# A change to a kernel

A Trainium2 kernel in Tile. Each change is traced through the code before it is run; then its result is given, and at the end why.

## The inputs

From the reference program:

~~~python
kernel_name = 'mk_conv_seq_d1_conv_nchw512_10f044'
def setup_inputs(seed: int = 0):
    np.random.seed(seed)
    _w = jnp.asarray
    def _rec_inputs():
        import jax
        import jax.numpy as jnp
        _gk = jax.random.key(seed)
        x = 7.22e-05 + 1 * jax.random.normal(jax.random.fold_in(_gk, 1), (16, 512, 32, 32), jnp.float32)
        return x
    x = _rec_inputs()
    def _L0_conv_setup():
        import jax, jax.numpy as jnp
        import numpy as np
        NUM_HEADS = 4
        NUM_GROUPS = 8
        EPS = 1e-05
        key = jax.random.key(seed)
        ks = jax.random.split(key, 4)
        b, c, h, w = (16, 512, 32, 32)
        x = jax.random.normal(ks[0], (b, c, h, w), dtype=jnp.float32)
        norm_gamma = jnp.ones((c,), dtype=jnp.float32)
        norm_beta = jnp.zeros((c,), dtype=jnp.float32)
        qkv_w = jax.random.normal(ks[1], (3 * c, c), dtype=jnp.float32) * c ** (-0.5)
        qkv_b = jnp.zeros((3 * c,), dtype=jnp.float32)
        proj_w = jax.random.normal(ks[2], (c, c), dtype=jnp.float32) * c ** (-0.5)
        proj_b = jnp.zeros((c,), dtype=jnp.float32)
        return {'x': x, 'norm_gamma': norm_gamma, 'norm_beta': norm_beta, 'qkv_w': qkv_w, 'qkv_b': qkv_b, 'proj_w': proj_w, 'proj_b': proj_b}
    _L0_conv_all = _L0_conv_setup()
    _L0_conv_in = {k: v for k, v in _L0_conv_all.items() if k in ('norm_gamma', 'norm_beta', 'qkv_w', 'qkv_b', 'proj_w', 'proj_b', )}
    del _L0_conv_all
    return {
        "x": x,
        "L0_conv_norm_gamma": _L0_conv_in["norm_gamma"],
        "L0_conv_norm_beta": _L0_conv_in["norm_beta"],
        "L0_conv_qkv_w": _L0_conv_in["qkv_w"],
        "L0_conv_qkv_b": _L0_conv_in["qkv_b"],
        "L0_conv_proj_w": _L0_conv_in["proj_w"],
        "L0_conv_proj_b": _L0_conv_in["proj_b"],
    }
~~~

## The kernel

This version passes the check below. Parts that the changes do not touch are left out, as marked.

~~~python
import heapq
import math
from contextlib import ExitStack, nullcontext
import concourse.bass as bass
import concourse.tile as tile
from concourse import mybir
from concourse.bass import ds, ts
from concourse.masks import make_identity
from concourse._compat import with_exitstack
F32 = mybir.dt.float32
F32R = mybir.dt.float32r
I32 = mybir.dt.int32
AF = mybir.ActivationFunctionType
ALU = mybir.AluOpType
AX = mybir.AxisListType
P = 128
HEADS = 4
GROUPS = 8
EPS = 1e-5
BLK = 32
HALF = 512
C12 = 4096.0
DOWN = 1.0 - 2.0**-13
UP = 1.0 + 1.0 / C12
SEED = -C12 / (C12 + 1.0)
LIMIT = 1e20
def plain(t):
    return t.bitcast(F32)
class Norm:
    def __init__(self, nc, gn, ps, avg, neghalf, gamma, beta, ncc, n, tags=("acc", "acc")):
        self.tags = tags
        self.nc, self.gn, self.ps, self.avg, self.neghalf = nc, gn, ps, avg, neghalf
        self.gamma, self.beta, self.ncc, self.n = gamma, beta, ncc, n
        self.pin = lambda ins: ins
    def chunk(self, mv, x, c):
        for step in self.chunk_steps(mv, x, c):
            step()
    def chunk_steps(self, mv, x, c):
        nc = self.nc
        st = self.gn.tile([P, self.n // HALF, 6], F32, tag="st", name="st")
        def half(h):
            return nc.vector.bn_stats(st[:, h, :], x[:, ts(h, HALF)])
        def whole():
            return nc.vector.bn_aggr(mv[:, c, :], st.rearrange("p h s -> p (h s)"))
        return [lambda h=h: half(h) for h in range(self.n // HALF)] + [whole]
    def group(self, mv, first=0):
        for step in self.group_steps(mv, first):
            step()
        return self.result
    def group_steps(self, mv, first=0, sign=1.0):
        nc, gn, k = self.nc, self.gn, mv.shape[1]
        t = {}
        def tile_(n):
            t[n] = gn.tile([P, k], F32, tag=n, name=n)
            return t[n]
        def bank(n):
            tag = self.tags[n == "pv"]
            t[n] = self.ps.tile([P, HALF], F32, tag=tag, name=n)[:, :k]
            return t[n]
        def scale():
            ins = nc.vector.tensor_mul(tile_("sc"), t["rstd"], self.gamma[:, first : first + k])
            self.result = t["mu"], t["sc"]
            return ins
        return [
            lambda: nc.tensor.matmul(bank("pm"), self.avg, mv[:, :, 0], start=True, stop=True),
            lambda: nc.vector.tensor_sub(tile_("d"), mv[:, :, 0], t["pm"]),
            lambda: nc.vector.tensor_mul(tile_("d2"), t["d"], t["d"]),
            lambda: nc.vector.tensor_add(tile_("vv"), t["d2"], mv[:, :, 1]),
            lambda: nc.vector.tensor_scalar_mul(tile_("mu"), t["pm"], sign),
            lambda: nc.tensor.matmul(bank("pv"), self.avg, t["vv"], start=True, stop=True),
            lambda: nc.vector.tensor_scalar_add(tile_("ve"), t["pv"], EPS),
            lambda: nc.gpsimd.tensor_tensor(
                tile_("rstd"), t["ve"], self.neghalf[:, :k], ALU.pow
            ),
            scale,
        ]
    def shift(self, mu, sc, first=0):
        nc, k = self.nc, mu.shape[1]
        t = self.gn.tile([P, k], F32, tag="t", name="t")
        self.pin(nc.vector.tensor_mul(t, mu, sc))
        sh = self.gn.tile([P, k], F32, tag="sh", name="sh")
        self.pin(nc.vector.tensor_sub(sh, self.beta[:, first : first + k], t))
        return sh
    def apply(self, xn, x, sc, sh, c, on_scalar):
        i = slice(c, c + 1)
        if on_scalar:
            return self.nc.scalar.activation(
                xn, x, AF.Identity, bias=sh[:, i], scale=sc[:, i]
            )
        return self.nc.vector.tensor_scalar(xn, x, sc[:, i], sh[:, i], ALU.mult, ALU.add)
@with_exitstack
def attention_block(
    ctx: ExitStack,
    tc: tile.TileContext,
    x: bass.AP,
# ... lines 96 to 103 left out
):
    nc = tc.nc
    B, C, N = x.shape
    NCC = C // P
    NH2 = N // HALF
    NB = N // P
    GC = C // GROUPS
    SCALE = 1.0 / math.sqrt(C // HEADS)
    assert C // HEADS == P and P % GC == 0 and GC % 32 == 0 and NCC == 4 and NH2 == 2
    dims = (B, C, N, NCC, NH2, NB, GC, SCALE)
    const = ctx.enter_context(tc.tile_pool(name="const", bufs=1))
    avg = const.tile([P, P], F32, name="avg")
    neghalf = const.tile([P, NCC], F32, name="neghalf")
    gamma_sb = const.tile([P, NCC], F32, name="gamma_sb")
    beta_sb = const.tile([P, NCC], F32, name="beta_sb")
    qkb_sb = const.tile([P, 2 * NCC], F32, name="qkb_sb")
    vb_sb = const.tile([P, NCC], F32, name="vb_sb")
    projb_sb = const.tile([P, NCC], F32, name="projb_sb")
    flag = const.tile([1, 1], I32, name="flag")
# ... lines 123 to 126 left out
    redo = nc.values_load(flag[0:1, 0:1], min_val=0, max_val=1,
                          skip_runtime_bounds_check_because="a comparison's result: 0 or 1")
    with tc.If(redo > 0, label="redo"):
        with ExitStack() as general:
            general_path(general, tc, x, sources, out, consts, dims)
class Job:
    def __init__(self, name, needs, first, second, finish, passes, whole=False):
        self.name, self.needs, self.whole = name, needs, whole
        self.first, self.second, self.finish = first, second, finish
        self.behind, self.hold, self.lets_go, self.over, self.held = None, False, False, False, None
        self.cost = 0.857 * passes if whole else 3 * 0.227 * passes
AHEAD = 2
BANKS = 6
LAG = 4
SPLIT = (1,)
NEGATIVE = (0, 2, 3)
UNITS = tuple((2 * j + half + 2, ("w", j, half)) for j in range(8) for half in range(2)), (
    (4, ("w", 0, 0)), (5, ("w", 0, 1)), (6, ("w", 2, 0)), (7, ("w", 2, 1)),
    (8, ("w", 3, 0)), (9, ("w", 3, 1)), (9, ("d", 1, 0)), (9, ("s", 1, 0)),
    (10, ("d", 1, 1)), (10, ("s", 1, 1)),
    (11, ("w", 4, 0)), (12, ("w", 4, 1)), (13, ("h", 1, 0)), (13, ("h", 1, 1)),
    (14, ("w", 5, 0)), (15, ("w", 5, 1)), (16, ("w", 6, 0)), (17, ("w", 6, 1)),
    (18, ("w", 7, 0)), (19, ("w", 7, 1)),
)
ENDS = [{kind_j for _, kind_j in units[:2]} for units in UNITS], [
    {kind_j for _, kind_j in units[-2:]} for units in UNITS]
SUM_COST = 0.857 - len(SPLIT) / 8 * (0.857 - 3 * 0.227)
ORDERS = ((1, 4, 6, 2, 5, 7, 3), (1, 6, 7, 5, 3, 4, 2))
TOGETHER = ((1,), (6,), (7, 5), (3, 4), (2,))
CHAIN = (1, 6, 5, 3)
BEFORE = {p: (-1.0 / UP) ** i for i, p in enumerate(CHAIN)}
AFTER = {p: (-UP) ** i for i, p in enumerate(CHAIN)}
ADDS_TO = {1: ("c11",), 2: ("c11",), 6: ("c21",), 7: ("c21", "c22"), 4: ("c21",), 5: ("c22",),
           3: ("c12",)}
FACTOR_A = {1: "a11", 2: "a12", 3: "s4", 4: "a22", 5: "s1", 6: "s2", 7: "s3"}
FACTOR_B = {1: "b11", 2: "b21", 3: "b22", 4: "t4", 5: "t1", 6: "t2", 7: "t3"}
SUMS_A = (("s1", "+", "a21", "a22"), ("s2", "-", "s1", "a11"), ("s3", "-", "a11", "a21"),
          ("s4", "-", "a12", "s2"))
SUMS_B = {"t1": ("b12", "b11"), "t2": ("b22", "t1"), "t3": ("b22", "b12"), "t4": ("t2", "b21")}
def fast_path(ctx, tc, x, sources, out, consts, flag, dims):
    nc = tc.nc
    B, C, N, NCC, NH2, NB, GC, SCALE = dims
    gamma, beta, qkv_wT, qk_b, v_b, proj_wT, proj_b = sources
    avg, neghalf, gamma_sb, beta_sb, qkb_sb, vb_sb, projb_sb = consts
    DRAM, PSUM = bass.MemoryType.DRAM, bass.MemoryType.PSUM
    KAPPA = SCALE * UP**3
    KC = NCC // 2
    one = ctx.enter_context(tc.tile_pool(name="one", bufs=1))
    big = ctx.enter_context(tc.tile_pool(name="big", bufs=37))
    lpool = ctx.enter_context(tc.tile_pool(name="l", bufs=1))
    vpool = ctx.enter_context(tc.tile_pool(name="v", bufs=NB - len(SPLIT)))
    wpool = ctx.enter_context(tc.tile_pool(name="w", bufs=6))
    ypool = ctx.enter_context(tc.tile_pool(name="y", bufs=5))
    gn = ctx.enter_context(tc.tile_pool(name="gn", bufs=2))
    dpool = ctx.enter_context(tc.tile_pool(name="rows", bufs=4, space=DRAM))
    kept = ctx.enter_context(tc.tile_pool(name="kept", bufs=1, space=DRAM))
    ps = ctx.enter_context(tc.tile_pool(name="ps", bufs=1, space=PSUM))
    ps_o = ctx.enter_context(tc.tile_pool(name="ps_o", bufs=1, space=PSUM))
    banks_in_turn = list(range(BANKS))
    def new_bank(name, hold=False):
        k = banks_in_turn.pop(0)
        if not hold:
            banks_in_turn.append(k)
        return ps.tile([P, HALF], F32, tag=f"acc{k}", name=name), k
    def let_go(k):
        banks_in_turn.append(k)
    latest = {}
    def pin(ins):
        latest[ins.ins.engine] = tc.keep_in_program_order(ins)
        return ins
    act, dve, pool, sp, pe = nc.scalar, nc.vector, nc.gpsimd, nc.sync, nc.tensor
    def whole_tile(name, dtype=F32):
        return big.tile([P, N], dtype, tag="big", name=name)
    def upper(h, a, on_scalar=False):
        if on_scalar:
            pin(act.mul(h, a, DOWN))
        else:
            pin(dve.tensor_scalar_mul(h, a, DOWN))
    done = set()
    def parts(key, a, side, on_scalar=False):
        t = [whole_tile(f"{'_'.join(map(str, key))}_{i}", F32R) for i in range(3)]
        return t, part_steps(t, a, side, on_scalar, key)
# ... lines 209 to 211 left out
        def last():
            pin(dve.scalar_tensor_tensor(r, sf, -C12, hf, ALU.mult, ALU.add))
            done.add(key)
# ... lines 215 to 226 left out
    for key in ([("qk", p, g) for p in ORDERS[0] for g in range(2)]
                + [(k, i) for k in ("v", "proj") for i in range(NCC)]):
        n = "kept_" + "_".join(map(str, key))
        kept_w[key] = kept.tile([P, 3 * HALF], F32, tag=n, name=n)
    def new_w(b, key):
        t = wpool.tile([P, 3 * HALF], F32R, tag="w", name=f"w_{b}_{'_'.join(map(str, key))}")
        wt[b, key] = [t[:, ts(i, HALF)] for i in range(3)]
        return plain(t)
    def load_w(b, key):
        pin(sp.dma_start(new_w(b, key), kept_w[key]))
        done.add(("w", b, key))
    def load_raw(key, t, eng=None):
        site, m = key
        raw_w[key] = t
        if site == "v":
            pin((eng or sp).dma_start(t, qkv_wT[ts(m, P), 2 * C : 3 * C]))
        else:
            pin((eng or sp).dma_start(
                t.rearrange("p (c n) -> p c n", c=NCC),
                proj_wT.rearrange("(c p) n -> p c n", p=P)[:, :, ts(m, P)],
            ))
        done.add(("raw", key))
    def load_factors(g, eng=None):
        src = qkv_wT.rearrange("(c p) n -> p c n", p=P)
        t = [whole_tile(f"blocks_{g}_{i}") for i in range(4)]
        for i, name in enumerate(("a11", "a12", "a21", "a22", "s1", "s2", "s3", "s4")):
            raw_w[name, g] = t[i // 2][:, ts(i % 2, HALF)]
            if i < 4:
                for w in range(2):
                    m = w * HEADS + 2 * g + i // 2
                    pin((eng or sp).dma_start(
                        raw_w[name, g][:, ts(w, KC * P)].rearrange("p (c n) -> p c n", c=KC),
                        src[:, ds(KC * (i % 2), KC), ts(m, P)],
                    ))
    def factor_sums(g):
        def sum_(to, sign, i, j):
            f = dve.tensor_add if sign == "+" else dve.tensor_sub
            pin(f(raw_w[to, g], raw_w[i, g], raw_w[j, g]))
        def scale(p):
            t = raw_w[FACTOR_A[p], g]
            pin(act.mul(t, t, BEFORE[p]))
        return ([lambda s=s: sum_(*s) for s in SUMS_A]
                + [lambda p=p: scale(p) for p in CHAIN[1:]])
    def make_w(b, key, on_scalar=True):
        full_w[b, key] = new_w(b, key)
        source = (FACTOR_A[key[1]], key[2]) if key[0] == "qk" else key
        return part_steps(wt[b, key], lambda: raw_w[source], "w", on_scalar, ("w", b, key))
    def keep_w(b, key):
        pin(pool.dma_start(kept_w[key], full_w.pop((b, key))))
    begun, in_chain = set(), {}
    raw_b, part_b, qkr, qp, kp, vs, os_, op = {}, {}, {}, {}, {}, {}, {}, {}
    def qk_job(b, p, pair):
        g, w = divmod(pair, 2)
        key, name = ("qk", p, g), FACTOR_B[p]
        def a(k, c):
            return wt[b, key][k][:, ts(w * KC + c, P)]
        def moving(k, c):
            return part_b[b, name][k][:, ts(c, HALF)]
        def first():
            return [(a(1, c), moving(2, c)) for c in range(KC)]
        def second():
            return [(a(k, c), moving(k // 2, c)) for c in range(KC) for k in (0, 2)]
        def finish(bank):
            if (b, w, 2 * g) not in qkr:
                for h in (2 * g, 2 * g + 1):
                    qkr[b, w, h] = whole_tile(f"qk_{b}_{w}_{h}")
            scale = AFTER.get(p, -1.0 if p == 4 else 1.0)
            for name in ADDS_TO[p]:
                row, half = int(name[1]) - 1, int(name[2]) - 1
                c = qkr[b, w, 2 * g + row][:, ts(half, HALF)]
                m = w * HEADS + 2 * g + row
                if (b, pair, name) not in begun:
                    begun.add((b, pair, name))
                    pin(act.activation(c, bank, AF.Identity, bias=qkb2[:, m : m + 1],
                                       scale=scale))
                elif abs(scale) == 1.0:
                    (pin(dve.tensor_add(c, c, bank)) if scale > 0 else
                     pin(dve.tensor_sub(c, c, bank)))
                else:
                    pin(dve.scalar_tensor_tensor(c, bank, scale, c, ALU.mult, ALU.add))
            done.add(("qk", b, p, pair))
        job = Job(("qk", b, p, pair), [("w", b, key), ("xp", b, name)], first, second, finish, KC)
        i = CHAIN.index(p) if p in CHAIN else -1
        if i >= 0:
            job.hold, job.lets_go = True, i == len(CHAIN) - 1
            job.behind = in_chain.get((b, pair))
            in_chain[b, pair] = job
        return job
    def whole_qk_job(b, w, h, half):
        m = w * HEADS + h
        def second():
            return [(raw_w[f"a{h % 2 + 1}{c // KC + 1}", h // 2][:, ts(w * KC + c % KC, P)],
                     x_of(b, c, half)) for c in range(NCC)]
        def finish(bank):
            if half == 0:
                qkr[b, w, h] = whole_tile(f"qk_{b}_{w}_{h}")
            pin(act.activation(qkr[b, w, h][:, ts(half, HALF)], bank, AF.Identity,
                               bias=qkb2[:, m : m + 1], scale=1.0 / UP))
            done.add(("qkw", b, w, h, half))
        return Job(("qkw", b, w, h, half), [("xn", b, c, half) for c in range(NCC)], None, second,
                   finish, NCC, True)
    again = {}
    def load_again(b, m, half):
        t = again[b, m, half] = ypool.tile([P, HALF], F32, tag="y", name=f"y_{b}_{m}_{half}")
        pin(pool.dma_start(t, x[b, ts(m, P), ts(half, HALF)]))
    def proj_job(b, m, half):
        i = ts(half, HALF)
        key = ("proj", m)
        def w(k, c):
            return wt[b + 1, key][k][:, ts(c, P)]
        def first():
            return [(w(1, c), op[b, c][2][:, i]) for c in range(NCC)]
        def second():
            return [(w(k, c), op[b, c][k // 2][:, i]) for c in range(NCC) for k in (0, 2)]
        def finish(bank):
            assert ("pb", m) in done
            t = again.pop((b, m, half))
            pin(dve.scalar_tensor_tensor(t, bank, pb2[:, m : m + 1], t, ALU.add, ALU.add))
            pin((sp if b == B - 1 else pool).dma_start(out[b, ts(m, P), i], t))
        return Job(("proj", b, m, half), [("w", b + 1, key)] + [("op", b, c) for c in range(NCC)],
                   first, second, finish, NCC)
    def v_job(b, j):
        whole = b == 0
        def w(k, c):
            return wt[b, ("v", c)][k]
        def block(c):
            return f"b{c // KC + 1}{j // (NB // 2) + 1}"
        i = lambda c: ds(c % KC * HALF + j % (NB // 2) * P, P)
        def first():
            return [(part_b[b, block(c)][2][:, i(c)], w(1, c)) for c in range(NCC)]
        def second():
            if whole:
                return [(raw_b[b, block(c)][:, i(c)], raw_w["v", c]) for c in range(NCC)]
            return [(part_b[b, block(c)][k // 2][:, i(c)], w(k, c))
                    for c in range(NCC) for k in (0, 2)]
        def finish(bank):
            if whole:
                vs[b, j] = (vpool.tile([P, C], F32, tag="vp00" if j in SPLIT else "v",
                                       bufs=1 if j in SPLIT else None, name=f"v_{b}_{j}"))
                pin(act.copy(vs[b, j], bank))
            elif j in SPLIT:
                vp[b, j] = [vpool.tile([P, C], F32R, tag=f"vp{SPLIT.index(j)}{i}", bufs=1,
                                       name=f"vp_{b}_{j}_{i}") for i in range(3)]
                vs[b, j] = whole_tile(f"v_{b}_{j}")[:, :C]
                pin(act.mul(vs[b, j], bank, UP))
                z = start["v", b, NB - 1] - 4
                spread(z, z + 6, part_steps(vp[b, j], lambda: vs[b, j], "w", True, ("vp", b, j)))
            else:
                vs[b, j] = vpool.tile([P, C], F32, tag="v", name=f"v_{b}_{j}")
                pin(act.mul(vs[b, j], bank, -UP if j in NEGATIVE else 1.0))
        half = j // (NB // 2)
        needs = [("xn", b, c, half) for c in range(NCC)] if whole else [
            k for c in range(NCC) for k in (("w", b, ("v", c)), ("xp", b, block(c)))]
        return Job(("v", b, j), needs, first, second, finish, NCC, whole)
    pt, tot, po, ep, vp = {}, {}, {}, {}, {}
    def score_job(b, h, j, half):
        i = ts(half, HALF)
        def finish(bank):
            if half == 0:
                pt[b, h, j] = whole_tile(f"p_{b}_{h}_{j}")
            pin(act.activation(pt[b, h, j][:, i], bank, AF.Exp, scale=KAPPA))
        def first():
            return [(kp[b, h][1][:, ts(j, P)], qp[b, h][2][:, i])]
        def second():
            return [(kp[b, h][k][:, ts(j, P)], qp[b, h][k // 2][:, i]) for k in (0, 2)]
        return Job(("att", b, h, j, half), [("qp", b, h), ("kp", b, h)], first, second, finish, 1)
    def split_exponentials(b, h, j):
        ep[b, h, j], steps = parts(("ep", b, h, j), lambda: pt[b, h, j], "x", True)
        return steps
    def sum_up(b, h, kind, j, half):
        i = ts(half, HALF)
        unit = b, h, kind, j, half
        first, last = (unit[2:] in ends[b > 0] for ends in ENDS)
        if first:
            po[half] = ps_o.tile([P, HALF], F32, tag=f"o{half}", name=f"po_{b}_{h}_{half}")
        def add(w, m, stop=False):
            pin(pe.matmul(po[half], w, m, start=first, stop=stop, skip_group_check=True))
        if kind == "w":
            add(vs[b, j][:, ts(h, P)], pt[b, h, j][:, i], last)
        elif kind == "s":
            pin(act.mul(po[half], po[half], SEED))
        else:
            assert {("ep", b, h, j), ("vp", b, j)} <= done, unit
            for k in (1,) if kind == "d" else (0, 2):
                add(vp[b, j][k][:, ts(h, P)], ep[b, h, j][2 if k == 1 else k // 2][:, i])
        if last:
            if half == 0:
                os_[b, h] = whole_tile(f"o_{b}_{h}")
            pin(act.copy(os_[b, h][:, i], po[half]))
            done.add(("o", b, h, half))
    def running_sum(b, h, j):
        if j == 0:
            return
        t = pt[b, h, j]
        if j == 1:
            tot[b, h] = whole_tile(f"tot_{b}_{h}")
            pin(dve.tensor_add(tot[b, h], pt[b, h, 0], t))
        else:
            pin(dve.tensor_add(tot[b, h], tot[b, h], t))
        if j == NB - 1 and (b, h) != (B - 1, HEADS - 1):
            denominators(b, h)
    spans = one.tile([BLK, B * HEADS], F32, name="spans")
    rinv = {}
    def sums_over_keys(b, h):
        turned = whole_tile(f"tt_{b}_{h}")
        pin(dve.transpose(turned, tot.pop((b, h))))
        part = lpool.tile([P, N // BLK], F32, tag="part", name=f"part_{b}_{h}")
        pin(dve.tensor_reduce(part, turned.rearrange("p (c m) -> p c m", m=BLK), AX.X, ALU.add))
        l = lpool.tile([BLK, 4, BLK], F32, tag="l", name=f"l_{b}_{h}")
        pin(dve.tensor_add(l[:, 0, :], part[ts(0, BLK), :], part[ts(1, BLK), :]))
        pin(dve.tensor_add(l[:, 1, :], part[ts(2, BLK), :], part[ts(3, BLK), :]))
        pin(dve.tensor_add(l[:, 2, :], l[:, 0, :], l[:, 1, :]))
        return l
    def span(b, h, l, r):
        worst = lpool.tile([BLK, BLK], F32, tag="worst", name=f"worst_{b}_{h}")
        i = b * HEADS + h
        pin(dve.scalar_tensor_tensor(
            worst, l, 1.0, r, ALU.mult, ALU.max, accum_out=spans[:, i : i + 1]
        ))
    def denominators(b, h):
        l = sums_over_keys(b, h)
        pin(dve.transpose(l[:, 3, :], l[:, 2, :]))
        r = lpool.tile([BLK, BLK], F32, tag="r", bufs=2, name=f"r_{b}_{h}")
        pin(dve.reciprocal(r, l[:, 3, :]))
        row = dpool.tile([1, N], F32, tag="row", name=f"row_{b}_{h}")
        pin(pool.dma_start(row.rearrange("o (c i) -> (o c) i", i=BLK), r))
        span(b, h, l[:, 3, :], r)
        rinv[b, h] = whole_tile(f"rinv_{b}_{h}")
        pin(pool.dma_start(rinv[b, h], row.to_broadcast((P, N))))
    def divide(b, h):
        o = os_[b, h]
        assert {("o", b, h, 0), ("o", b, h, 1)} <= done
        pin(dve.scalar_tensor_tensor(o, o, UP**2 if b else UP, rinv.pop((b, h)), ALU.mult, ALU.mult))
        done.add(("o", b, h))
    norm = {}
    def x_of(b, c, half):
        return raw_b[b, f"b{c // KC + 1}{half + 1}"][:, ts(c % KC, HALF)]
    def load_x(b, c, half, eng=None):
        name = f"b{c // KC + 1}{half + 1}"
        if (b, name) not in raw_b:
            raw_b[b, name] = whole_tile(f"x_{b}_{name}")
        pin((eng or pool).dma_start(x_of(b, c, half), x[b, ts(c, P), ts(half, HALF)]))
    def chunk_steps(b, c):
        if c == 0:
            norm[b] = gn.tile([P, NCC, 2], F32, tag="mv", name=f"mv_{b}")
        mv = norm[b]
        st = gn.tile([P, NH2, 6], F32, tag="st", name=f"st_{b}_{c}")
        def half(i):
            pin(dve.bn_stats(st[:, i, :], x_of(b, c, i)))
        def both():
            pin(dve.bn_aggr(mv[:, c, :], st.rearrange("p h s -> p (h s)")))
        return [lambda i=i: half(i) for i in range(NH2)] + [both]
    def group_steps(b, k=None):
        k = k or slice(0, NCC)
        n = k.stop - k.start
        t = {}
        def small(name):
            t[name] = gn.tile([P, n], F32, tag=f"{name}{n}", name=f"{name}_{b}_{k.start}")
            return t[name]
        def bank(name, columns):
            a = new_bank(f"{name}_{b}_{k.start}")[0][:, :n]
            t[name] = a
            pin(pe.matmul(a, avg, columns, start=True, stop=True))
        def about():
            mv = norm[b]
            pin(dve.tensor_sub(small("d"), mv[:, k, 0], t["pm"]))
            pin(dve.tensor_mul(small("d2"), t["d"], t["d"]))
            pin(dve.tensor_add(small("vv"), t["d2"], mv[:, k, 1]))
            pin(dve.tensor_copy(small("mu"), t["pm"]))
        def root():
            pin(dve.tensor_scalar_add(small("ve"), t["pv"], EPS))
            pin(pool.tensor_tensor(small("rstd"), t["ve"], neghalf[:, :n], ALU.pow))
        def scale():
            pin(dve.tensor_mul(small("sc"), t["rstd"], gamma_sb[:, k]))
            pin(dve.tensor_mul(small("t"), t["mu"], t["sc"]))
            pin(dve.tensor_sub(small("sh"), beta_sb[:, k], t["t"]))
            for c in range(n):
                norm[b, k.start + c] = t["sc"][:, c : c + 1], t["sh"][:, c : c + 1]
        return [
            lambda: bank("pm", norm[b][:, k, 0]), about, lambda: bank("pv", t["vv"]), root, scale,
        ]
    def normalise(b, c, half, on_scalar=False):
        sc, sh = norm[b, c]
        t = x_of(b, c, half)
        if on_scalar:
            pin(act.activation(t, t, AF.Identity, bias=sh, scale=sc))
        else:
            pin(dve.tensor_scalar(t, t, sc, sh, ALU.mult, ALU.add))
        done.add(("xn", b, c, half))
    def x_sum(b, name):
        i, j = (raw_b[b, k] for k in SUMS_B[name])
        raw_b[b, name] = whole_tile(f"x_{b}_{name}")
        pin(dve.tensor_sub(raw_b[b, name], i, j))
    def x_parts(b, name, on_scalar=False):
        if name[0] == "b":
            row, half = int(name[1]) - 1, int(name[2]) - 1
            assert all(("xn", b, KC * row + c, half) in done for c in range(KC))
        part_b[b, name], steps = parts(("xp", b, name), lambda: raw_b[b, name], "x", on_scalar)
        return steps
    def qk_parts(b, h, on_scalar=False):
        if b == 0 and h < 2:
            assert all(("qkw", b, w, h, i) in done for w in range(2) for i in range(NH2)), (b, h)
        else:
            pairs = [h // 2 * 2 + w for w in range(2)]
            assert all(("qk", b, p, pair) in done for p in ORDERS[b > 0] for pair in pairs), (b, h)
        qp[b, h], first = parts(("qp", b, h), lambda: qkr[b, 0, h], "x", on_scalar)
        kp[b, h], second = parts(("kp", b, h), lambda: qkr[b, 1, h], "w", on_scalar)
        return [s for two in zip(first, second) for s in two]
    def o_parts(b, h, on_scalar=False):
        assert ("o", b, h) in done
        op[b, h], steps = parts(("op", b, h), lambda: os_[b, h], "x", on_scalar)
        return steps
    names = []
    for b in range(B):
        names += [("v", b, j) for j in range(NB)]
        if b == 0:
            names += [("qkw", b, w, h, half)
                      for h in range(2) for w in range(2) for half in range(NH2)]
        if b == 0:
            names += [("qk", b, p, pair) for p in ORDERS[0] for pair in (2, 3)]
        else:
            names += [("qk", b, p, pair) for ps_ in TOGETHER for pair in range(NCC) for p in ps_]
        if b:
            names += [("proj", b - 1, m, half) for m in range(NCC) for half in range(NH2)]
        names += [("att", b, h, j, half)
                  for h in range(HEADS) for j in range(NB) for half in range(NH2)]
    make = {"v": v_job, "qkw": whole_qk_job, "qk": qk_job, "proj": proj_job, "att": score_job}
    jobs = [make[n[0]](*n[1:]) for n in names]
    begins, now = [], 0.0
    for job in jobs:
        begins.append(now)
        now += job.cost + (SUM_COST if job.name[0] == "att" else 0.0)
    begins.append(now)
    start = dict(zip(names, begins))
    needed = {n: begins[max(0, i - AHEAD)] for i, n in enumerate(names)}
    tasks, count = [], [0]
    def at(time, step):
        count[0] += 1
        heapq.heappush(tasks, (time, count[0], step))
    def spread(a, z, steps):
        for i, s in enumerate(steps):
            at(a + (z - a) * i / len(steps), s)
    def lazily(make_steps, n, *args):
        held = []
        def step(i):
            if i == 0:
                held.extend(make_steps(*args))
                assert len(held) == n, (len(held), n)
            held[i]()
        return [lambda i=i: step(i) for i in range(n)]
    def run_tasks(until):
        while tasks and tasks[0][0] <= until:
            heapq.heappop(tasks)[2]()
    def head(b, h):
        if h < HEADS:
            return start["att", b, h, 0, 0]
        return start["v", b + 1, 0] if b + 1 < B else begins[-1]
    FETCH = 9.0
    for n in names:
        kind, b, *rest = n
        due = needed[n] - FETCH
        if kind == "v" and b and rest[0] == 0:
            for c in range(NCC):
                if b == 1:
                    at(due - 30 + 5 * c, lambda c=c: load_raw(("v", c), whole_tile(f"rv_{c}")[:, :HALF]))
                    spread(due - 20 + 5 * c, due - 16 + 5 * c, lazily(make_w, 3, 1, ("v", c)))
                    at(due - 14 + 5 * c, lambda c=c: keep_w(1, ("v", c)))
                else:
                    at(due, lambda b=b, c=c: load_w(b, ("v", c)))
        elif kind == "qk" and b and rest[1] in (0, 2):
            at(due, lambda b=b, p=rest[0], g=rest[1] // 2: load_w(b, ("qk", p, g)))
        elif kind == "proj" and rest[1] == 0:
            key = ("proj", rest[0])
            if b == 0:
                at(due - 14, lambda key=key: load_raw(key, whole_tile(f"rp_{key[1]}")[:, :HALF]))
                at(due - 1, lambda m=rest[0]: projection_bias(m))
                spread(due, due + 2, lazily(make_w, 3, 1, key))
                at(due + 5, lambda key=key: keep_w(1, key))
            else:
                at(due, lambda b=b, key=key: load_w(b + 1, key))
    at(-60, lambda: [load_raw(("v", c), ypool.tile([P, HALF], F32, tag="y", name=f"rv0_{c}"))
                     for c in range(NCC)])
    at(-50, lambda: load_factors(0))
    at(-45, lambda: load_factors(1))
    first_qk = start["qk", 0, ORDERS[0][0], 2]
    need_sum = {4: ("t1", "t2", "t4"), 7: ("t3",)}
    steps, late = [], []
    for i, p in enumerate(ORDERS[0]):
        to = steps if i < 5 else late
        to += [lambda n=n: x_sum(0, n) for n in need_sum.get(p, ())]
        if i == 1:
            to += factor_sums(1)
        to += lazily(x_parts, 3, 0, FACTOR_B[p], True)
        to += lazily(make_w, 3, 0, ("qk", p, 1))
        to.append(lambda p=p: keep_w(0, ("qk", p, 1)))
    spread(-2.0, -1.0, steps[:14])
    spread(11.0, 46.0, steps[14:])
    spread(first_qk - 3, first_qk + 5, late)
    steps = factor_sums(0)
    for i, p in enumerate(ORDERS[0]):
        steps += lazily(make_w, 3, 0, ("qk", p, 0))
        steps.append(lambda p=p: keep_w(0, ("qk", p, 0)))
    spread(22.0, 48.0, steps[:16])
    spread(start["att", 0, 0, 0, 0] + 8, start["att", 0, 3, 0, 0] + 12, steps[16:])
    last_x = {}
    def last_loads():
        t = raw_w["last"] = whole_tile("last_w")[:, :C]
        pin(sp.dma_start(t, proj_wT[ts(HEADS - 1, P), :]))
        for m in range(NCC):
            last_x[m] = whole_tile(f"last_x_{m}")
            pin(pool.dma_start(last_x[m], x[B - 1, ts(m, P), :]))
    for b in range(B):
        if b:
            t0, t1, t2, t3 = (head(b - 1, h) for h in range(HEADS))
            for c in range(NCC):
                for half in range(NH2):
                    at(t0 + 2 + c, lambda c=c, b=b, half=half: load_x(b, c, half))
                u = t0 + 4 * (b == 1) + 3 * c
                spread(u + 12, u + 15, lazily(chunk_steps, 3, b, c))
            u = t1 + 6 * (b == 1)
            for later, s in zip((6, 7, 15, 16, 19), lazily(group_steps, 5, b)):
                at(u + later, s)
            spread(u + 21, u + 27, [lambda b=b, c=c, half=half: normalise(b, c, half)
                                      for c in range(NCC) for half in range(NH2)])
            spread(t2 + 8, t3 + 18, [
                s for n in ("b11", "b21", "b12", "b22") for s in lazily(x_parts, 3, b, n, True)
            ])
            a = head(b - 1, HEADS)
            steps = []
            for n in (("t1", "t2"), ("t3",)):
                steps += [lambda b=b, n=i: x_sum(b, n) for i in n]
                steps += lazily(x_parts, 3, b, n[-1], True)
            spread(a - 4, a + 13, steps + lazily(x_parts, 3, b, "t1", True))
            z = start["qk", b, 7, 0]
            spread(z, z + 6, [lambda b=b: x_sum(b, "t4")] + lazily(x_parts, 3, b, "t4", True))
        if b == 0:
            z = start["qk", b, ORDERS[0][0], 2]
            spread(z + 1, z + 9, lazily(qk_parts, 6, b, 0, True))
            z = start["att", b, 0, 0, 0]
            spread(z + 3, z + 14, lazily(qk_parts, 6, b, 1, True))
        else:
            z = start["qk", b, ORDERS[1][-1], 3] + 3
            spread(z, z + 8, lazily(qk_parts, 6, b, 0, True))
            spread(z + 8, z + 16, lazily(qk_parts, 6, b, 1, True))
        for h in range(2, HEADS):
            spread(head(b, h - 2) + 10, head(b, h - 1) + 4, lazily(qk_parts, 6, b, h, b == 0))
        for h in range(HEADS):
            at(head(b, h + 1) + 12, lambda b=b, h=h: divide(b, h))
        if b == B - 1:
            a = head(b, HEADS - 1)
            for h in range(HEADS - 1):
                spread(a + 2 + 4 * h if h < 2 else a + 13, a + 5 + 4 * h if h < 2 else a + 17,
                       lazily(o_parts, 3, b, h, True))
            at(a - 30, last_loads)
            for m in range(NCC):
                at(a, lambda m=m: load_w(B, ("proj", m)))
        else:
            a = start["qk", b + 1, ORDERS[1][1], 2]
            z = start["proj", b, 0, 0] - 4
            for h in range(HEADS):
                u = a + (z - a) * h / HEADS
                spread(u, u + (z - a) / HEADS, lazily(o_parts, 3, b, h, True))
            for m in range(NCC):
                for half in range(NH2):
                    at(start["proj", b, m, half] - 7,
                       lambda b=b, m=m, half=half: load_again(b, m, half))
    pb2 = one.tile([P, NCC], F32, name="pb2")
    def projection_bias(m):
        a = new_bank(f"pb_{m}")[0][:, :1]
        for c in range(NCC):
            pin(pe.matmul(a, raw_w["proj", m][:, ts(c, P)], vb_sb[:, c : c + 1],
                          start=(c == 0), stop=(c == NCC - 1)))
        pin(dve.tensor_add(pb2[:, m : m + 1], a, projb_sb[:, m : m + 1]))
        done.add(("pb", m))
    qkb2 = one.tile([P, 2 * NCC], F32, name="qkb2")
    def qk_biases():
        pin(dve.tensor_scalar_mul(qkb2, qkb_sb, 1.0 / UP))
    at(3.0, qk_biases)
    primer = one.tile([BLK, 1], F32, name="primer")
    ones = one.tile([BLK, 1], F32, name="ones")
    pin(pool.memset(ones, 1.0))
    for c in range(NCC):
        for half in range(NH2):
            load_x(0, c, half, (sp, act)[half])
    for t, src in ((gamma_sb, gamma), (beta_sb, beta), (qkb_sb, qk_b), (vb_sb, v_b),
                   (projb_sb, proj_b)):
        pin(pool.dma_start(t, src))
    pin(act.activation(primer, ones, AF.Exp))
    pin(dve.memset(avg, 0.0))
    for g in range(P // GC):
        pin(dve.memset(avg[ts(g, GC), ts(g, GC)], 1.0 / GC))
    pin(dve.memset(neghalf, -0.5))
    run_tasks(-5.0)
    first_v = jobs[: NB // 2]
    for job in first_v:
        job.bank = new_bank(f"first_{job.name[2]}")[0]
    stats = [chunk_steps(0, c) for c in range(NCC)]
    groups = [group_steps(0, slice(c, c + 1)) for c in range(NCC)]
    def values(c, some):
        for job in some:
            w, m = job.second()[c]
            pin(pe.matmul(job.bank, w, m, start=(c == 0), stop=(c == NCC - 1)))
    def warm(n):
        for _ in range(n):
            pin(pe.matmul(idle, avg, avg, start=True, stop=True))
    idle = ps_o.tile([P, HALF], F32, tag="o0", name="idle")[:, :P]
    warm(14)
    for s in stats[0]:
        s()
    nothing = lambda: None
    for c in range(NCC):
        more = stats[c + 1] if c + 1 < NCC else [nothing] * 3
        steps, early = groups[c], max(0, c - 2)
        if c < 2:
            fill = [lambda: warm(3 * c), lambda: warm(2 + 5 * c)]
        else:
            fill = [lambda j=j: values(c - 2, first_v[j : j + 1]) for j in range(2)]
        fill[0]()
        steps[0]()
        more[0]()
        steps[1]()
        fill[1]()
        more[1]()
        steps[2]()
        steps[3]()
        more[2]()
        steps[4]()
        for half in range(NH2):
            normalise(0, c, half, True)
        if c >= 2:
            values(c - 2, first_v[2:])
    values(NCC - 2, first_v)
    values(NCC - 1, first_v)
    run_tasks(-1.0)
    for job in first_v:
        job.finish(job.bank)
    def ready(job):
        missing = [k for k in job.needs if k not in done]
        assert not missing, (job.name, missing)
    def emit_first(job):
        name = "acc_" + "_".join(map(str, job.name))
        if job.behind:
            job.bank, job.held = job.behind.bank, job.behind.held
        else:
            job.bank, job.held = new_bank(name, job.hold)
        if job.whole:
            return
        ready(job)
        products = job.first()
        for i, (w, m) in enumerate(products):
            pin(pe.matmul(job.bank, w, m, start=(i == 0 and not job.behind),
                          stop=(i == len(products) - 1), skip_group_check=True))
        pin(act.mul(job.bank, job.bank, SEED))
    def emit_second(job):
        ready(job)
        products = job.second()
        for i, (w, m) in enumerate(products):
            pin(pe.matmul(job.bank, w, m, start=(job.whole and i == 0),
                          stop=(i == len(products) - 1), skip_group_check=True))
        job.finish(job.bank)
        job.over = True
        if job.lets_go:
            let_go(job.held)
    waiting, summing = [], []
    def catch_up(n):
        while waiting and waiting[0][0] <= n:
            sum_up(*waiting.pop(0)[1])
        while summing and summing[0][0] <= n:
            b, h, j = summing.pop(0)[1]
            if b and j in SPLIT:
                for step in split_exponentials(b, h, j):
                    step()
            running_sum(b, h, j)
    emitted = len(first_v)
    run_tasks(begins[emitted])
    for n, job in enumerate(jobs):
        if n < len(first_v):
            continue
        kind = job.name[0]
        ahead = 1 if kind in ("v", "proj") else AHEAD
        while (emitted < len(jobs) and emitted <= n + ahead
               and (jobs[emitted].behind is None or jobs[emitted].behind.over)):
            emit_first(jobs[emitted])
            emitted += 1
        emit_second(job)
        catch_up(n if kind == "att" else n + LAG)
        if kind == "att":
            b, h, j, half = job.name[1:]
            if (j, half) == (0, 0):
# ... lines 816 to 821 left out
    last_w = raw_w["last"]
    catch_up(len(jobs) + LAG)
    h = HEADS - 1
    l = sums_over_keys(b, h)
    every = lpool.tile([P, BLK], F32, tag="part", name="every")
# ... lines 827 to 829 left out
    inv = whole_tile("rinv_last")
    for half in range(NH2):
        i, k = ts(half, HALF), HALF // BLK
        pin(dve.transpose(
# ... lines 834 to 837 left out
    span(b, h, l[:, 2, :], every[:BLK])
    total = lpool.tile([BLK, BLK], F32, tag="total", name="total")
    row = lpool.tile([BLK, BLK], F32, tag="total_row", name="total_row")
    all_ = gn.tile([1, 1], F32, tag="fine", name="fine")
    pin(dve.memset(total, 0.0))
    pin(dve.tensor_reduce(total[:, :1], spans, AX.X, ALU.add))
    pin(dve.transpose(row, total))
    pin(dve.tensor_reduce(all_, row[:1], AX.X, ALU.add))
    pin(dve.tensor_scalar(flag, all_, LIMIT, 0.0, ALU.is_le, ALU.is_equal))
    outputs = [(m, half) for half in range(NH2) for m in range(NCC)]
    banks = {}
    def last_first(m, half):
        n, name = len(banks), f"last_{m}_{half}"
        a = banks[m, half] = (new_bank(name)[0] if n < BANKS else
                              ps_o.tile([P, HALF], F32, tag=f"o{n - BANKS}", name=name))
        for c in range(h):
            pin(pe.matmul(a, wt[B, ("proj", m)][1][:, ts(c, P)],
                          op[b, c][2][:, ts(half, HALF)], start=(c == 0), stop=(c == h - 1),
                          skip_group_check=True))
        pin(act.mul(a, a, SEED))
    def last_second(m, half):
        for c in range(h):
            for k in (0, 2):
                pin(pe.matmul(banks[m, half], wt[B, ("proj", m)][k][:, ts(c, P)],
                              op[b, c][k // 2][:, ts(half, HALF)], start=False, stop=False,
                              skip_group_check=True))
    last_first(*outputs[0])
    for i, (m, half) in enumerate(outputs):
        if i + 1 < len(outputs):
            last_first(*outputs[i + 1])
        last_second(m, half)
    for i, (m, half) in enumerate(outputs):
        a, k = banks[m, half], ts(half, HALF)
        pin(pe.matmul(a, last_w[:, ts(m, P)], os_[b, h][:, k], start=False, stop=True,
                      skip_group_check=True))
# ... lines 873 to 878 left out
def general_path(ctx, tc, x, sources, out, consts, dims):
    nc = tc.nc
    B, C, N, NCC, NH2, NB, GC, SCALE = dims
    qkv_wT, proj_wT = sources[2], sources[5]
    avg, neghalf, gamma_sb, beta_sb, qkb_sb, vb_sb, projb_sb = consts
    pool = ctx.enter_context(tc.tile_pool(name="g_one", bufs=1))
    work = ctx.enter_context(tc.tile_pool(name="g_two", bufs=2))
    rows = ctx.enter_context(tc.tile_pool(name="g_rows", bufs=NB))
    ps_s = ctx.enter_context(tc.tile_pool(name="g_ps_s", bufs=1, space=bass.MemoryType.PSUM))
    ps_t = ctx.enter_context(tc.tile_pool(name="g_ps_t", bufs=2, space=bass.MemoryType.PSUM))
    ps_a = ctx.enter_context(tc.tile_pool(name="g_ps_a", bufs=2, space=bass.MemoryType.PSUM))
    ident = pool.tile([P, P], F32, name="ident")
    make_identity(nc, ident)
    wqkv = [pool.tile([P, 3 * C], F32, name=f"gw_{c}") for c in range(NCC)]
    wproj = [pool.tile([P, C], F32, name=f"gwp_{c}") for c in range(NCC)]
# ... lines 894 to 897 left out
    def product(lhs, rhs):
        acc = ps_a.tile([P, HALF], F32, tag="acc", name="g_acc")
        for c in range(NCC):
            nc.tensor.matmul(acc, lhs(c), rhs(c), start=(c == 0), stop=(c == NCC - 1))
        return acc
    with tc.For_i(0, B, 1) as b:
        xs = [pool.tile([P, N], F32, name=f"gx_{c}") for c in range(NCC)]
        xn = [pool.tile([P, N], F32, name=f"gxn_{c}") for c in range(NCC)]
        vs = [pool.tile([P, C], F32, name=f"gv_{j}") for j in range(NB)]
        q = [pool.tile([P, N], F32, name=f"gq_{w}") for w in range(2)]
        o = [pool.tile([P, N], F32, name=f"go_{h}") for h in range(HEADS)]
        mv = work.tile([P, NCC, 2], F32, tag="mv", name="g_mv")
# ... lines 910 to 919 left out
        for h in range(HEADS):
            for w in range(2):
                i = w * HEADS + h
                for half in range(NH2):
                    acc = product(
                        lambda c: wqkv[c][:, ts(i, P)], lambda c: xn[c][:, ts(half, HALF)]
# ... lines 926 to 929 left out
            l = work.tile([P, NB], F32, tag="l", name="g_l")
            ps = []
            for pair in range(NB // 2):
                s = ps_s.tile([P, 2, N], F32, tag="s", name="g_s")
                for i in range(2):
                    for half in range(NH2):
                        nc.tensor.matmul(
                            s[:, i, ts(half, HALF)], q[0][:, ts(2 * pair + i, P)],
                            q[1][:, ts(half, HALF)], start=True, stop=True,
                        )
                nmax = work.tile([P, 2], F32, tag="nmax", name="g_nmax")
                nc.vector.tensor_reduce(nmax, s, AX.X, ALU.max, negate=True)
                nc.scalar.mul(nmax, nmax, SCALE)
                for i in range(2):
                    p = rows.tile([P, N], F32, tag="p", name="g_p")
                    nc.scalar.activation(
                        p, s[:, i, :], AF.Exp, bias=nmax[:, i : i + 1], scale=SCALE,
                        accum_out=l[:, 2 * pair + i : 2 * pair + i + 1],
                    )
                    ps.append(p)
            rinv = work.tile([P, NB], F32, tag="rinv", name="g_rinv")
            nc.vector.reciprocal(rinv, l)
            for qb, p in enumerate(ps):
                nc.scalar.activation(p, p, AF.Identity, scale=rinv[:, qb : qb + 1])
                pT = work.tile([P, NB, P], F32, tag="pT", name="g_pT")
                for g in range(NB // 4):
                    t = ps_t.tile([P, 4, P], F32, tag="t", name="g_t")
# ... lines 957 to 959 left out
                acc = ps_a.tile([P, HALF], F32, tag="acc", name="g_po")
# ... lines 961 to 968 left out
        for i in range(NCC):
            for half in range(NH2):
                acc = product(lambda c: wproj[c][:, ts(i, P)], lambda c: o[c][:, ts(half, HALF)])
                y = work.tile([P, HALF], F32, tag="y", name="g_y")
# ... lines 973 to 977 left out
def kernel(**inputs):
# ... lines 979 to 981 left out
    def a(name):
        return np.asarray(inputs[name])
    def columns(v):
        return np.ascontiguousarray(v.reshape(-1, 128).T)
# ... lines 986 to 1001 left out
    args = [
        nc.dram_tensor(f"in_{n}", v.shape, mybir.dt.from_np(v.dtype), kind="ExternalInput").ap()
        for n, v in arrays.items()
    ]
    args.append(nc.dram_tensor("out_y", (b, c, h * w), F32, kind="ExternalOutput").ap())
# ... lines 1007 to 1011 left out
~~~

## The check

Each version is built for the chip and then run in the instruction-level simulator with its race detector on. The run must end, and the outputs must be finite and agree with the reference within bounds. A version can fail by a data race, a semaphore race, a deadlock, NaN or inf, wrong values, a read of memory that it has not written, or a refusal by the build. The simulator fills memory that was never written with NaN and refuses most reads of bytes that still belong to an earlier tile. Tile gives a tile its slot at its first write; tiles of one tag take their slots in the order in which the code first writes them, while other ready work may be reordered; a deadlock over slots is found when the kernel is built.

## Change 1, to the kernel above

~~~diff
--- before.py
+++ after.py
@@ -136,7 +136,7 @@
         self.behind, self.hold, self.lets_go, self.over, self.held = None, False, False, False, None
         self.cost = 0.857 * passes if whole else 3 * 0.227 * passes
 AHEAD = 2
-BANKS = 6
+BANKS = 8
 LAG = 4
 SPLIT = (1,)
 NEGATIVE = (0, 2, 3)
@@ -151,8 +151,8 @@
 ENDS = [{kind_j for _, kind_j in units[:2]} for units in UNITS], [
     {kind_j for _, kind_j in units[-2:]} for units in UNITS]
 SUM_COST = 0.857 - len(SPLIT) / 8 * (0.857 - 3 * 0.227)
-ORDERS = ((1, 4, 6, 2, 5, 7, 3), (1, 6, 7, 5, 3, 4, 2))
-TOGETHER = ((1,), (6,), (7, 5), (3, 4), (2,))
+ORDERS = ((1, 4, 6, 2, 5, 7, 3), (1, 6, 7, 5, 4, 3, 2))
+TOGETHER = ((1,), (6, 7), (5, 4), (3, 2))
 CHAIN = (1, 6, 5, 3)
 BEFORE = {p: (-1.0 / UP) ** i for i, p in enumerate(CHAIN)}
 AFTER = {p: (-UP) ** i for i, p in enumerate(CHAIN)}
@@ -181,7 +181,6 @@
     dpool = ctx.enter_context(tc.tile_pool(name="rows", bufs=4, space=DRAM))
     kept = ctx.enter_context(tc.tile_pool(name="kept", bufs=1, space=DRAM))
     ps = ctx.enter_context(tc.tile_pool(name="ps", bufs=1, space=PSUM))
-    ps_o = ctx.enter_context(tc.tile_pool(name="ps_o", bufs=1, space=PSUM))
     banks_in_turn = list(range(BANKS))
     def new_bank(name, hold=False):
         k = banks_in_turn.pop(0)
@@ -378,7 +377,7 @@
         needs = [("xn", b, c, half) for c in range(NCC)] if whole else [
             k for c in range(NCC) for k in (("w", b, ("v", c)), ("xp", b, block(c)))]
         return Job(("v", b, j), needs, first, second, finish, NCC, whole)
-    pt, tot, po, ep, vp = {}, {}, {}, {}, {}
+    pt, tot, po, bank_of, ep, vp = {}, {}, {}, {}, {}, {}
     def score_job(b, h, j, half):
         i = ts(half, HALF)
         def finish(bank):
@@ -398,7 +397,7 @@
         unit = b, h, kind, j, half
         first, last = (unit[2:] in ends[b > 0] for ends in ENDS)
         if first:
-            po[half] = ps_o.tile([P, HALF], F32, tag=f"o{half}", name=f"po_{b}_{h}_{half}")
+            po[half], bank_of[half] = new_bank(f"po_{b}_{h}_{half}", True)
         def add(w, m, stop=False):
             pin(pe.matmul(po[half], w, m, start=first, stop=stop, skip_group_check=True))
         if kind == "w":
@@ -413,6 +412,7 @@
             if half == 0:
                 os_[b, h] = whole_tile(f"o_{b}_{h}")
             pin(act.copy(os_[b, h][:, i], po[half]))
+            let_go(bank_of[half])
             done.add(("o", b, h, half))
     def running_sum(b, h, j):
         if j == 0:
@@ -540,10 +540,13 @@
     for b in range(B):
         names += [("v", b, j) for j in range(NB)]
         if b == 0:
-            names += [("qkw", b, w, h, half)
-                      for h in range(2) for w in range(2) for half in range(NH2)]
-        if b == 0:
-            names += [("qk", b, p, pair) for p in ORDERS[0] for pair in (2, 3)]
+            whole = [("qkw", b, w, h, half)
+                     for h in range(2) for w in range(2) for half in range(NH2)]
+            split = [("qk", b, p, pair) for p in ORDERS[0] for pair in (2, 3)]
+            names += whole[:4]
+            for i in range(4):
+                names += [whole[4 + i], split[i]]
+            names += split[4:]
         else:
             names += [("qk", b, p, pair) for ps_ in TOGETHER for pair in range(NCC) for p in ps_]
         if b:
@@ -719,7 +722,7 @@
     run_tasks(-5.0)
     first_v = jobs[: NB // 2]
     for job in first_v:
-        job.bank = new_bank(f"first_{job.name[2]}")[0]
+        job.bank, job.held = new_bank(f"first_{job.name[2]}", True)
     stats = [chunk_steps(0, c) for c in range(NCC)]
     groups = [group_steps(0, slice(c, c + 1)) for c in range(NCC)]
     def values(c, some):
@@ -729,7 +732,8 @@
     def warm(n):
         for _ in range(n):
             pin(pe.matmul(idle, avg, avg, start=True, stop=True))
-    idle = ps_o.tile([P, HALF], F32, tag="o0", name="idle")[:, :P]
+    idle, idle_bank = new_bank("idle", True)
+    idle = idle[:, :P]
     warm(14)
     for s in stats[0]:
         s()
@@ -760,6 +764,8 @@
     run_tasks(-1.0)
     for job in first_v:
         job.finish(job.bank)
+        let_go(job.held)
+    let_go(idle_bank)
     def ready(job):
         missing = [k for k in job.needs if k not in done]
         assert not missing, (job.name, missing)
@@ -847,9 +853,8 @@
     outputs = [(m, half) for half in range(NH2) for m in range(NCC)]
     banks = {}
     def last_first(m, half):
-        n, name = len(banks), f"last_{m}_{half}"
-        a = banks[m, half] = (new_bank(name)[0] if n < BANKS else
-                              ps_o.tile([P, HALF], F32, tag=f"o{n - BANKS}", name=name))
+        name = f"last_{m}_{half}"
+        a = banks[m, half] = new_bank(name)[0]
         for c in range(h):
             pin(pe.matmul(a, wt[B, ("proj", m)][1][:, ts(c, P)],
                           op[b, c][2][:, ts(half, HALF)], start=(c == 0), stop=(c == h - 1),
~~~

### Trace

1. The diff in order.
 - `BANKS` 6→8: tags `acc0..acc7`, all eight PSUM banks.
 - `ORDERS[1]` and `TOGETHER`: order of the b≥1 qk jobs.
 - `ps_o` pool removed.
 - `bank_of` added; `po[half]` now comes from `new_bank(..., True)` and is freed by `let_go` after the copy.
 - b=0 names: the last four `qkw` jobs alternate with `split[0..3]`.
 - `first_v` and `idle` hold banks and free them after the finishes.
 - `last_first` always uses `new_bank`.

2. Bank total. The Trainium skill gives 8 banks of 2 KiB per partition. `ps` has eight tags, bufs=1, [P,512] fp32 each, so 8 banks. Old: 6 plus `o0`,`o1`. It fits exactly.

3. Prologue banks. `first_v` pops 0–3, `idle` pops 4, and the queue is [5,6,7]. The eight `group_steps` calls take 5,6,7,5,6,7,5,6. Each `pm` is read by `about` and each `pv` by `root` before its bank returns, three allocations later. `let_go` then follows the four finishes. The tasks due by -5 are loads only and take no bank.

4. Can `po` starve or collide? During attention 2 banks are held, so 6 rotate, with at most 3 scores in flight (n, n+1, n+2). For b≥1 a head's half 0 ends at offset 18 and half 1 at 19, while the next head's first unit falls at 16+4=20. For b=0 the figures are 16/17 against 18/19. So `bank_of[half]` is freed before it is overwritten. After head 3, `catch_up(n + LAG)` on the first v job drains up to offset 20, before any chain takes a bank.

5. Chains for b≥1: four banks held, four rotating. In flight there are at most two non-chain jobs plus one `projection_bias`. 1→6→5→3 keeps its order; 7 still opens c22 before 5, and 6 opens c21 before 7 and 4. With n = 6 of pair 3, the job two ahead is 5 of pair 0, whose `behind` (6 of pair 0) is over. t4 is made from z to z+4.5, and 4 of pair 0 is emitted near z+8.2. The arithmetic is unchanged.

6. `last_first`: by then nothing is held, so eight outputs get eight different banks. That is the same count as 6+2 before.

7. The b=0 reordering also moves `start`. A whole job costs 0.857·4=3.428 and a split qk job 3·0.227·2=1.362. Eight v: 27.42. New times: whole0–3 to 41.14, whole4 to 44.56, 1p2 44.56–45.93, whole5 to 49.35, 1p3 to 50.72, whole6 to 54.14, 4p2 to 55.51, whole7 to 58.93, 4p3 to 60.30. So `first_qk = start["qk", 0, ORDERS[0][0], 2]` falls from 54.85 to 44.56. `spread(first_qk - 3, first_qk + 5, late)` now starts at 41.56; 15 items, spacing 0.533. The tasks at (11,46) and (22,48) have not moved.

8. Does the `w` tag (bufs=6) survive this? Write "p,g" for the tile of `("qk", p, g)`. First writes by time:
 - 1,1 at the start (`steps[:14]`); 4,1 near 18; 6,1 near 26.
 - 1,0: `factor_sums(0)` has 7 items, so index 7, 22+7·1.625=33.4, kept at 38.25.
 - 2,1 at 33.6.
 - 4,0 (index 11) at 39.88, last step 43.13, kept at 44.75.
 - 5,1 at 41.48, taking 1,0's slot.
 - 7,1 (late index 4) at 43.70.
 - 6,0 (index 15) at 46.38. `steps[:16]` ends on its first step, and the rest waits for `steps[16:]`, from 73.9+8.
 - 3,1 (late index 11) at 47.43.

9. 7,1 at 43.70 finds six live: 1,1 4,1 6,1 2,1 4,0 5,1. 4,0 is freed by its `keep_w` DMA on the Pool queue, emitted a little later. All of 4,0's steps stand ahead of 7,1's write, so the DMA needs nothing behind it. This one resolves.

10. 6,0 at 46.38: live are 1,1 4,1 6,1 2,1 5,1 7,1. It needs 1,1, last read by 1p3's second products. The `run_tasks` call inside the loop is left out. `needed` is `begins[i - AHEAD]`, consistent with tasks up to `begins[n+1]` at the end of trip n. Then 6,0 is emitted after whole5, when 1p3's `emit_first` with its `act.mul(job.bank, job.bank, SEED)` already stands ahead. 1p3's second products on PE can run and 1,1 is freed.

11. 3,1 at 47.43 falls in the same batch, ahead of 49.35. Live: 4,1 6,1 2,1 5,1 7,1 6,0. The keeps of the g=1 tiles free nothing while jobs still read them. 6,0 lasts until after 82. The earliest release is 4,1, whose last reader is 4p3.

12. What must happen before 4p3 reads it? 4p2's `emit_first` comes in trip 1p3 (n+2), after that batch. Its `act.mul(job.bank, job.bank, SEED)` is therefore behind 3,1's first write on ScalarE. `make_w` has `on_scalar=True`; `upper` then is `pin(act.mul(h, a, DOWN))`. The head of `part_steps` is left out, but `upper` with `on_scalar` is the printed writer that fits its first step. `pin` holds each engine to program order through `tc.keep_in_program_order`, so the scheduler may not move the seed ahead.

13. The cycle: 3,1's ScalarE write waits for 4,1's slot; 4,1 waits for the second products of 4p2 and 4p3; 4p2's second products accumulate (`start` false) on a bank that the seed `act.mul` must first scale; that seed is behind 3,1's write. PE is in order too, so 4p3 cannot pass 4p2. Running tasks earlier in the trip would only put the write further ahead.

14. Did the earlier version have the same cycle? Old `first_qk` was 54.85, so 7,1 came at 53.98 and 3,1 at 57.71. At 53.98 the batch followed the last whole job, with 1p2 and 1p3 already seeded; 1,1 came free. At 57.71 the batch followed 4p2, with 4p3 already seeded; 4,1 came free. It closed by the two-job lookahead, which the shift of ten units removes.

15. Weighing: the bank rework holds in every phase traced. The fault is the slot order of tag `w` in batch 0, fixed by pinned order and so present on every schedule. It should appear while the kernel is built, before any value is computed. The residual doubt is the unseen head of `part_steps` and the unseen loop tail. Forecast: deadlock over the six `w` slots.

Verdict before the run: it deadlocks (chance of passing: 7 in 100).

### Result

The version deadlocked.

~~~text
DeadlockException: Deadlock detected!
Tile w_0_qk_3_1_542 (needed by I-543, InstActivation from kernel.py::201) is waiting for a slot of tag 'w' of pool 'w' (bufs=6); all of that tag's slots are held by w_0_qk_2_1_449, w_0_qk_4_1_390, w_0_qk_5_1_488, w_0_qk_6_0_538, w_0_qk_6_1_418, w_0_qk_7_1_501.
If the tiles on a line above must be live at the same time, raise bufs= for their tag or give some of them another tag.
  line 1012, in kernel: with tile.TileContext(nc) as tc:
~~~

## Trying a fix

Steps 11 to 13 found it: `w_0_qk_3_1_542` waits ahead of the seed of 4p2, which `w_0_qk_4_1_390` needs. The fault is `late`'s anchor, which the interleaving moved. Its two `make_w` writes must follow their slot's last readers, 1p3 and 4p3.

~~~diff
--- before.py
+++ after.py
@@ -612,5 +612,5 @@
     at(-50, lambda: load_factors(0))
     at(-45, lambda: load_factors(1))
-    first_qk = start["qk", 0, ORDERS[0][0], 2]
+    first_qk = start["qk", 0, ORDERS[0][2], 2]
     need_sum = {4: ("t1", "t2", "t4"), 7: ("t3",)}
     steps, late = [], []
@@ -625,5 +625,5 @@
     spread(-2.0, -1.0, steps[:14])
     spread(11.0, 46.0, steps[14:])
-    spread(first_qk - 3, first_qk + 5, late)
+    spread(first_qk - 6, first_qk + 2, late)
     steps = factor_sums(0)
     for i, p in enumerate(ORDERS[0]):
~~~

6p2 starts at 60.30, so `late` runs from 54.30: 7,1 is written at 56.43, past 1p3, and 3,1 at 60.17, likely in the batch after 4p3. 6,0 at 46.38 takes 4,0's slot, kept at 44.75. Job 7 is first emitted near 65.75, so both are ready. Tag `big` counts at most about 36 of 37 in this stretch. The main doubt is a second fault in the reordered chains of b at least 1. Chance of passing: 70 in 100.

The patched version passed the check.

The pass confirms the moved anchor in the simulator; the patched version was not run on a chip. The patch cures the fault and keeps the job order and banks. It gives up the earlier `late` and adds slack: "must follow their slot's last readers" is false, since it suffices that the seeds of 1p3 and 4p3 are ahead, as at 53.98 and 57.71 before the change. 3,1 falls at 60.16, not "60.17". The `big` count and the batch placement remain unproven; the placement rests on the left-out loop tail.

## Why change 1 failed

The first write of a tile takes its tag's slot, and a pinned engine cannot pass a write that waits for one; both come from the code and the check's text. So, when all of the tag's slots are held, there has to be one holder for which whatever its remaining uses need from that engine is emitted before the write. Before the change, `late` stood late enough for the seeds of jobs 1 and 4 to be ahead.

On a chip. The build stops while the instructions are being ordered, so no program exists and nothing reaches a chip.

The trace in hindsight. The trace's forecast was right. Steps 11 to 13 decided it, and the message prints the live set that step 11 lists. The spread times, recounted, hold. Step 3 is false in one count: "The eight `group_steps` calls". There are four calls, each taking two banks, so eight bank takes; the sequence 5,6,7,5,6,7,5,6 stands. Steps 10 and 12 rested on the left-out loop tail and the left-out head of `part_steps`; the message settles that 3,1's first writer is an Activation and supports the batch placement. The failing build never ran the bank rework of steps 2 to 6. The patched version keeps it and passes.

To carry over. When a change moves a tile's first write against other work in pinned order, such as through task times that derive from `start[...]`, list the live tiles of its tag at that write. Check that one holder can be freed: whatever its remaining uses need from the engine of the write, directly or through other engines, has to be emitted before that write.
